# A change to a kernel

A Trainium2 kernel in Tile. Each change is traced through the code before it is run; then its result is given, and at the end why.

## The inputs

From the reference program:

~~~python
kernel_name = 'mk_cond_resid_d1_seqx_r2_0a40cd'
_drawn_inputs = setup_inputs
def setup_inputs(seed: int=0):
    np.random.seed(seed)
    _w = jnp.asarray
    def _rec_inputs():
        import jax
        import jax.numpy as jnp
        _rk = jax.random.key(seed)
        x = -0.000125 + 0.9999 * jax.random.normal(jax.random.fold_in(_rk, 1), (8, 512, 512), jnp.float32)
        _lenS = 512 - jax.random.randint(jax.random.fold_in(_rk, 7), (8,), 0, max(1, 512 // 4) + 1, jnp.int32)
        _lenS2 = 512 - jax.random.randint(jax.random.fold_in(_rk, 8), (8,), 0, max(1, 512 // 4) + 1, jnp.int32)
        cond_1024 = -0.00493535 + 1.00056 * jax.random.normal(jax.random.fold_in(_rk, 11), (8, 512), jnp.float32)
        return (x, cond_1024)
    x, cond_1024 = _rec_inputs()
    def _L0_cond_setup():
        import jax, jax.numpy as jnp
        import numpy as np
        INPUT_DIM = 512
        LATENT_DIM = 512
        key = jax.random.key(seed)
        ks = jax.random.split(key, 8)
        B, T = (64, 256)
        concat_dim = INPUT_DIM + LATENT_DIM
        s = lambda fan_in: 1.0 / np.sqrt(fan_in)
        return {'x': jax.random.normal(ks[0], (B, T, INPUT_DIM), dtype=jnp.float32), 'h0': jax.random.normal(ks[1], (B, LATENT_DIM), dtype=jnp.float32), 'w_W': jax.random.uniform(ks[2], (concat_dim, 2 * LATENT_DIM), jnp.float32, -s(concat_dim), s(concat_dim)), 'w_b': jax.random.uniform(ks[3], (2 * LATENT_DIM,), jnp.float32, -s(concat_dim), s(concat_dim)), 'wx_W': jax.random.uniform(ks[4], (INPUT_DIM, LATENT_DIM), jnp.float32, -s(INPUT_DIM), s(INPUT_DIM)), 'wx_b': jax.random.uniform(ks[5], (LATENT_DIM,), jnp.float32, -s(INPUT_DIM), s(INPUT_DIM)), 'wh_W': jax.random.uniform(ks[6], (LATENT_DIM, LATENT_DIM), jnp.float32, -s(LATENT_DIM), s(LATENT_DIM)), 'wh_b': jax.random.uniform(ks[7], (LATENT_DIM,), jnp.float32, -s(LATENT_DIM), s(LATENT_DIM))}
    _L0_cond_all = _L0_cond_setup()
    _L0_cond_in = {k: v for k, v in _L0_cond_all.items() if k in ('w_W', 'w_b', 'wx_W', 'wx_b', 'wh_W', 'wh_b')}
    del _L0_cond_all
    return {'x': x, 'cond_1024': cond_1024, 'L0_cond_w_W': _L0_cond_in['w_W'], 'L0_cond_w_b': _L0_cond_in['w_b'], 'L0_cond_wx_W': _L0_cond_in['wx_W'], 'L0_cond_wx_b': _L0_cond_in['wx_b'], 'L0_cond_wh_W': _L0_cond_in['wh_W'], 'L0_cond_wh_b': _L0_cond_in['wh_b']}
def setup_inputs(seed=0):
    import zlib
    import numpy as np
    out = dict(_drawn_inputs(seed))
    spreads = {}
    factors = {'L0_cond_w_b': 25.789, 'L0_cond_wx_b': 2.765, 'L0_cond_wh_b': 5.617}
    for name, (base, spread) in spreads.items():
        noise = np.random.default_rng([zlib.crc32(name.encode()), seed]).standard_normal(out[name].shape)
        drawn = base * np.exp(spread * noise) if base else spread * noise
        out[name] = jnp.asarray(drawn.astype(out[name].dtype))
    for name, factor in factors.items():
        out[name] = (out[name] * factor).astype(out[name].dtype)
    return out
~~~

## The kernel

This version passes the check below.

~~~python
from contextlib import ExitStack
import concourse.bass as bass
import concourse.tile as tile
from concourse import mybir
from concourse._compat import with_exitstack
F32 = mybir.dt.float32
BF16 = mybir.dt.bfloat16
AF = mybir.ActivationFunctionType
ALU = mybir.AluOpType
PSUM = bass.MemoryType.PSUM
P = 128
NQ = 4
GS = 4
B = 8
HU = 64
DVE_FILL = 23
IDLE = 4
LAST = 4
SYNC = mybir.DependencyInfo(mybir.DependencyClass.Sync, mybir.DependencyReason.DATA)
ORDER = "A0 A1 A2 A3 D0 D1 D2 D3 H2 H3"
FIRST = "A0 x A1 x A2 x A3 D0 D1 D2 D3 H0 H1 H2 H3"
BANKS = {"A": 256, "D": 128, "H": 64}
HALF = 192
WIDE = 384
SUMS = ((2,), (2,), (2, 1), (2, 1), (1,), (1, 3), (3,), (3, 3))
Q01, Q23 = slice(0, 64), slice(64, 128)
COLS = slice(64, 448)
SC = slice(128, 512)
XP = {"A": slice(0, 256), "X": slice(256, 384), "D": slice(384, 512), "H": slice(512, 576)}
@with_exitstack
def tile_cond_rnn_residual(
    ctx: ExitStack,
    tc: tile.TileContext,
    x: bass.AP,
    xh: bass.AP,
    wx_d: bass.AP,
    wa_d: bass.AP,
    wd_d: bass.AP,
    wd3_d: bass.AP,
    bias_d: bass.AP,
    out: bass.AP,
    TC: int,
):
    nc = tc.nc
    NCH = x.shape[0]
    T = NCH * TC
    NG = T // GS
    const = ctx.enter_context(tc.tile_pool(name="const", bufs=1))
    xin_p = ctx.enter_context(tc.tile_pool(name="xin", bufs=4))
    out_p = ctx.enter_context(tc.tile_pool(name="outp", bufs=3))
    work = ctx.enter_context(tc.tile_pool(name="work", bufs=4))
    psum = ctx.enter_context(tc.tile_pool(name="psum", bufs=1, space=PSUM))
    xins = {}
    NX = NQ * TC * B // 2
    head = const.tile([P, NX + NQ * B], F32, name="head")
    nc.scalar.dma_start(out=head, in_=xh)
    hin = head[:, NX:].rearrange("p (k b) -> p k b", k=NQ)
    def load_x(c, half=slice(0, 2)):
        if c < NCH:
            if c not in xins:
                xins[c] = xin_p.tile([P, 2, NQ, TC * B // 2], F32, tag="xin", name=f"xin_{c}")
            nc.sync.dma_start(
                out=xins[c][:, half], in_=x[c].rearrange("p (e k n) -> p e k n", e=2, k=NQ)[:, half]
            )
    def x_of(c, k, t, n):
        e, t = divmod(t, TC // 2)
        if c == 0 and e == 0:
            first = head[:, :NX].rearrange("p (k n) -> p k n", k=NQ)
            return first[:, k, t * B : (t + n) * B]
        return xins[c][:, e, k, t * B : (t + n) * B]
    rows4 = const.tile([P, 512], F32, name="rows4")
    nc.vector.memset(rows4, 0.0)
    nc.scalar.dma_start(out=rows4[0:128:32], in_=bias_d)
    wx = const.tile([P, NQ, NQ, 384], F32, name="wx")
    for k in range(NQ):
        nc.sync.dma_start(out=wx[:, k], in_=wx_d[k])
    wa = const.tile([P, NQ, NQ, 256], F32, name="wa")
    for k in range(NQ):
        nc.sync.dma_start(out=wa[:, k], in_=wa_d[k])
    wd = const.tile([P, NQ, NQ, 128], F32, name="wd")
    nc.sync.dma_start(out=wd[:, :3], in_=wd_d)
    nc.sync.dma_start(out=wd[:, 3], in_=wd3_d)
    load_x(0, 1)
    def pair(n, name, rows, slots):
        return const.tile([P, 2, rows, slots], F32, name=name).rearrange("p c n s -> p n c s")
    NH = 2 * GS
    hT = [[pair(n, f"hT{n}{i}", 32, 3) for i in range(NH)] for n in "AB"]
    md0 = [[pair(n, f"md0{n}{i}", 32, m) for i in range(2)] for n, m in (("A", 2), ("B", 3))]
    md1 = [[pair(n, f"md1{n}{i}", 32, m) for i in range(2)] for n, m in (("A", 2), ("B", 3))]
    hd0 = [[pair(n, f"hd0{n}{i}", B, 3) for i in range(2)] for n in "AB"]
    zeros = const.tile([P, 512], F32, name="zeros")
    nc.vector.memset(zeros, 0.0)
    none = const.tile([P, 128], BF16, name="none")
    nc.vector.memset(none, 0.0)
    ones = const.tile([P, NQ, 32], F32, name="ones")
    nc.vector.memset(ones, 0.0)
    for j in range(NQ):
        nc.vector.memset(ones[32 * j : 32 * j + 1, j], 1.0)
    nc.scalar.activation(const.tile([P, 1], F32, name="table"), zeros[:, :1], AF.Sigmoid)
    for n, t_ in enumerate(hd0[0] + hd0[1] + md0[0] + md0[1] + hT[0] + hT[1] + md1[1]):
        (nc.vector if n < DVE_FILL else nc.gpsimd).memset(t_, 0.0)
    for t_ in md0[1]:
        nc.gpsimd.memset(t_[:, :, :, 1], 1.0)
    for t_ in hd0[0] + hd0[1]:
        nc.gpsimd.memset(t_[:, :, :, 1], -1.0)
    idle = const.tile([P, IDLE], F32, name="idle")
    tw = [const.tile([P, 2, 2, WIDE], F32, name=f"tw{n}") for n in range(4)]
    sx = [[const.tile([P, 2, GS * B], F32, name=f"sx{n}{q}") for q in range(2)] for n in range(4)]
    step_bias = const.tile([P, HALF], F32, name="stepbias")
    xs = [const.tile([P, 576], F32, name=f"xs{n}") for n in range(2)]
    u2 = const.tile([P, WIDE], F32, name="u2")
    u3 = const.tile([P, WIDE], F32, name="u3")
    both = const.tile([P, WIDE], F32, name="both")
    def state(hf, i, slot=2):
        s = i % GS
        return hT[hf][i % NH][:, B * s : B * s + B, :, slot]
    ctx.enter_context(tc.manual_schedule())
    banks = [
        {n: psum.tile([P, w], F32, name=f"{n}{q}") for n, w in BANKS.items()}
        for q in range(2)
    ]
    xps = [psum.tile([P, 512], F32, name=f"xp{q}") for q in range(2)]
    def mm(out_, lhsT, rhs, start=False):
        nc.tensor.matmul(
            out_, lhsT, rhs, start=start, stop=False, skip_group_check=True
        )
    for t_ in list(banks[0].values()) + list(banks[1].values()):
        mm(t_, none, none[:, :1].broadcast_to([P, t_.shape[1]]), start=True)
    def warm():
        mm(xps[1], zeros[:, :128], zeros)
    mm(xps[1], zeros[:, :128], zeros, start=True)
    warm()
    mm(xps[0], ones.rearrange("p j m -> p (j m)"), rows4, start=True)
    bias = const.tile([P, 512], F32, name="bias")
    nc.vector.tensor_copy(bias, xps[0])
    for t_ in xs:
        nc.gpsimd.memset(t_[:, :64], 0.0)
        nc.gpsimd.tensor_copy(t_[:, 64:128], bias[:, :64])
        nc.gpsimd.tensor_copy(t_[:, 512:], bias[:, 448:])
    for hf in range(2):
        for slot in (0, 2):
            nc.vector.tensor_copy(
                state(hf, 0, slot), hin[:, 2 * hf : 2 * hf + 2].rearrange("p c b -> p b c")
            )
    written = {}
    def act(key, out_, in_, func, **kw):
        inst = nc.scalar.activation(out_, in_, func, **kw).ins
        if key in written:
            tc.declare_no_dep(inst, written[key], reason="ordered through VectorE")
        written[key] = inst
        return inst
    def seed(g):
        nc.scalar.copy(xps[g % 2][:, COLS], bias[:, COLS])
    def prefill(g):
        c, t0 = divmod(g * GS, TC)
        for k in range(NQ):
            for j in range(NQ):
                mm(
                    xps[g % 2][32 * j : 32 * j + 32, 64:448],
                    x_of(c, k, t0, GS),
                    wx[:, k, j, :],
                )
            yield
    def prefill_two():
        yield from prefill(2)
        yield from prefill(3)
    def source(g, c0, c1):
        return xs[g % 2][:, c0:c1] if g else xps[0][:, c0 - 64 : c1 - 64]
    def spread(g, names):
        for n in names:
            skip = 64 if n == "A" and not g else 0
            nc.scalar.copy(banks[g % 2][n][:, skip:], source(g, XP[n].start + skip, XP[n].stop))
    def turn_x(g, e):
        c0 = XP["X"].start + 32 * e
        nc.vector.transpose(md1[e // 2][g % 2][:, :, e % 2, 1 + e // 2], source(g, c0, c0 + 32))
    def wx_of(kh, nh):
        return wx[:, 2 * kh : 2 * kh + 2, 2 * nh : 2 * nh + 2]
    def x_half(o, n, kh):
        return x_of(o // 2, slice(2 * kh, 2 * kh + 2), 8 * (o % 2) + GS * n, GS)
    def weight_sum(n, k=slice(0, 2), j=slice(0, 2)):
        a, b = [
            (wx_of(0, 1), wx_of(0, 0)),
            (wx_of(1, 1), tw[0]),
            (wx_of(1, 1), wx_of(0, 1)),
            (wx_of(1, 0), tw[1]),
        ][n]
        at = (slice(0, P), k, j)
        nc.vector.tensor_tensor(tw[n][at], a[at], b[at], ALU.subtract)
    def x_sum(o, n):
        t_ = [q[o % 2] for q in sx]
        a, b, op = [
            (x_half(o, 1, 0), x_half(o, 1, 1), ALU.add),
            (t_[0], x_half(o, 0, 0), ALU.subtract),
            (x_half(o, 0, 0), x_half(o, 1, 0), ALU.subtract),
            (x_half(o, 0, 1), t_[1], ALU.subtract),
        ][n]
        nc.gpsimd.tensor_tensor(t_[n], a, b, op)
    def products(o):
        t_ = [q[o % 2] for q in sx]
        p1 = (0, x_half(o, 0, 0), wx_of(0, 0))
        p2 = (0, x_half(o, 0, 1), wx_of(1, 0))
        p3 = (0, t_[3], wx_of(1, 1))
        p4 = (1, x_half(o, 1, 1), tw[3])
        p6 = (0, t_[1], tw[1])
        p7 = (1, t_[2], tw[2])
        def pair(left, right, k, c0=0, c1=WIDE):
            for j in range(NQ):
                bank, lhs, rhs = left if j < 2 else right
                mm(
                    xps[bank][32 * j : 32 * j + 32, COLS.start + c0 : COLS.start + c1],
                    lhs[:, k],
                    rhs[:, k, j % 2, c0:c1],
                    start=right is p7 and k == 0 and j >= 2,
                )
        def shared(k):
            for j in range(NQ):
                c0 = HALF * (1 - j // 2)
                mm(
                    xps[j // 2][32 * j : 32 * j + 32, COLS.start : COLS.start + HALF],
                    t_[0][:, k],
                    tw[0][:, k, j % 2, c0 : c0 + HALF],
                )
        pair(p1, p7, 0)
        yield
        pair(p1, p7, 1)
        yield
        pair(p2, p6, 0)
        yield
        pair(p2, p6, 1)
        yield
        pair(p4, p3, 0, 0, 288)
        yield
        pair(p4, p3, 0, 288)
        shared(0)
        yield
        shared(1)
        pair(p4, p3, 1, 0, 96)
        yield
        pair(p4, p3, 1, 96)
        yield
    def take(it, n=None):
        while n is None or n > 0:
            if next(it, it) is it:
                return
            n = None if n is None else n - 1
    def x_side():
        for o in range(2, NG // 2):
            yield from products(o)
    seed(1)
    take(prefill(0))
    warm()
    later = x_side()
    first = {1: prefill(1), 2: prefill_two()}
    weight_sum(0)
    spread(0, "HDA")
    for e in range(NQ):
        turn_x(0, e)
    pool_done = {}
    summed = []
    for i in range(T):
        g, s = divmod(i, GS)
        c, t = divmod(i, TC)
        ps = banks[g % 2]
        if t == 0 and c > 0:
            load_x(c + 3)
        if t == 0:
            ot = out_p.tile([P, TC, NQ, B], F32, tag="ot", name=f"ot_{c}")
        for n in (ORDER if i else FIRST).split():
            if n == "x":
                take(first[1], 1)
                continue
            bank, k = n[0], int(n[1])
            hs = hT[k // 2][i % NH][:, :, k % 2, 2]
            to, w_ = {
                "A": (ps["A"], wa) if k < 2 else (ps["A"][:, 64:], wa[:, :, :, 64:]),
                "D": (ps["D"], wd),
                "H": (ps["H"], wa[:, :, :, :64]),
            }[bank]
            if bank == "A" and i == 0:
                to, w_ = xps[0][:, :HALF], wa[:, :, :, 64:]
            for j in range(NQ):
                mm(to[32 * j : 32 * j + 32, :], hs, w_[:, k, j])
        if 1 <= i < 4:
            take(first[2], 2 if i == 3 else 3)
        else:
            take(later if i else first[1], 1)
        rows = slice(B * s, B * s + B)
        def scan(c_, out_, d0, d1):
            return nc.vector.tensor_tensor_scan(
                *[t_[:, :, c_].rearrange("p n c s -> p (n c s)") for t_ in (out_, d0, d1)],
                0.0,
                ALU.mult,
                ALU.add,
            ).ins
        pa = ps["A"][:, HU:] if i else xps[0][:, :HALF]
        raw = {
            "h": (pa[:, :HU], ps["H"]),
            "z": (pa[:, HU : 2 * HU], ps["D"][:, :HU]),
            "r": (pa[:, 2 * HU :], ps["D"][:, HU:]),
        }
        def turned(n, hf):
            t_ = work.tile([P, 2, 32], F32, tag=f"t{n}{hf}", name=f"t{n}{hf}_{i}")
            inst = nc.vector.transpose(t_.rearrange("p c n -> p (c n)"), raw[n][hf]).ins
            return t_[:, :, rows], inst
        r_done = [None, None]
        h_done = [None, None]
        def turn_r(hf):
            tr, _ = turned("r", hf)
            r_done[hf] = act(
                ("r", hf, g % 2, s),
                md0[hf][g % 2][:, rows, :, 1 + hf].rearrange("p n c -> p c n"),
                tr,
                AF.Sigmoid,
            )
        def turn_h(hf):
            inst = nc.vector.transpose(
                md1[hf][g % 2][:, :, :, hf].rearrange("p n c -> p c n"), raw["h"][hf]
            ).ins
            h_done[hf] = inst
            if hf == 0 and i + 1 - NH in pool_done:
                tc.add_manual_dep(inst, pool_done[i + 1 - NH].name, SYNC)
        def turn_z(hf):
            tz, _ = turned("z", hf)
            inst = nc.vector.memset(idle[:, IDLE - 2 + hf : IDLE - 1 + hf], 0.0).ins
            tc.add_manual_dep(inst, h_done[hf].name, SYNC)
            act(
                ("zc", hf, i % 2),
                hd0[hf][i % 2][:, :, :, 2].rearrange("p n c -> p c n"),
                tz,
                AF.Sigmoid,
                scale=-1.0,
            )
        def turn_part():
            nc.vector.transpose(md1[1][g % 2][:, :, :, 0].rearrange("p n c -> p c n"), ps["A"][:, :HU])
        ms = [
            work.tile([P, 2, B, 2 + hf], F32, tag=f"m{hf}", name=f"m{hf}_{i}").rearrange("p c n s -> p n c s")
            for hf in range(2)
        ]
        def memory(hf, q):
            c_ = slice(q, q + 1)
            scan(c_, ms[hf], md0[hf][g % 2][:, rows], md1[hf][g % 2][:, rows])
            act(("n", hf, q, i % NH), state(hf, i, 1)[:, :, c_], ms[hf][:, :, c_, 1 + hf], AF.Tanh)
        def update(hf, q):
            s1 = (i + 1) % GS
            new = hT[hf][(i + 1) % NH][:, B * s1 : B * s1 + B]
            return scan(slice(q, q + 1), new, hd0[hf][i % 2], hT[hf][i % NH][:, rows])
        turn_r(0)
        turn_h(0)
        turn_z(0)
        memory(0, 0)
        memory(0, 1)
        if i:
            turn_part()
        turn_r(1)
        update(0, 0)
        turn_h(1)
        turn_z(1)
        if i == 0:
            seed(2)
        memory(1, 0)
        update(0, 1)
        if i == T - 1:
            nc.gpsimd.tensor_tensor(
                ot[:, t, :2, :].rearrange("p c n -> p n c"),
                x_of(c, slice(0, 2), t, 1).rearrange("p c n -> p n c"),
                state(0, T),
                ALU.add,
            )
        memory(1, 1)
        update(1, 0)
        update(1, 1)
        for hf in range(2):
            act(("h", hf, (i + 1) % NH), state(hf, i + 1, 0), state(hf, i + 1), AF.Copy)
        if i < 3:
            load_x(i + 1)
        o, u = divmod(i, 2 * GS)
        nxt, two = o + 1 < NG // 2, o + 2 < NG // 2
        if i == 0:
            nc.scalar.copy(xs[1][:, SC], xps[1][:, COLS])
            spread(1, "H")
            turn_x(1, 0)
        add_ = nc.vector.tensor_tensor
        if u == 3 and o and nxt:
            add_(xs[0][Q23, SC], xps[0][Q23, COLS], both[Q23], ALU.add)
        elif u == 7 and two:
            nc.vector.tensor_copy(xs[0][Q01, SC], xps[0][Q01, COLS])
        elif u == 0 and o and nxt:
            add_(u3[Q23], xps[1][Q23, COLS], u2[Q23], ALU.add)
        ahead = 2 * o + (1 if u < 3 else 2 if u < 7 else 3)
        if ahead < NG:
            turn_x(ahead, (u + 1) % GS)
        lo = slice(COLS.start, COLS.start + HALF)
        if u == 0:
            spread(2 * o + 1, "D")
            if o and nxt:
                nc.scalar.copy(xps[0][Q01, lo], step_bias[Q01])
                nc.scalar.copy(xps[1][Q23, lo], step_bias[Q23])
        elif u == 1:
            spread(2 * o + 1, "A")
            if o == 0:
                seed(3)
        elif u == 2:
            if o == 0:
                nc.scalar.copy(xs[0][:, SC], xps[0][:, COLS])
            elif nxt:
                nc.scalar.copy(both[Q23, HALF:], xps[0][Q01, lo])
                nc.vector.tensor_copy(both[Q23, :HALF], xps[1][Q23, lo])
            if two:
                nc.scalar.copy(xps[0][Q01, COLS], bias[Q01, COLS])
        elif u == 3:
            if o == 0:
                nc.scalar.copy(xs[1][:, SC], xps[1][:, COLS])
            if two:
                x_sum(o + 2, 2)
        elif u == 4 and nxt:
            if o:
                add_(xs[1][Q01, SC], xps[1][Q01, COLS], u3[Q23], ALU.add)
            spread(2 * o + 2, "A")
            if two:
                x_sum(o + 2, 0)
        elif u == 5 and nxt:
            if o:
                add_(xs[1][Q23, SC], u3[Q23], both[Q23], ALU.add)
            if two:
                nc.scalar.copy(xps[0][Q23, COLS], xps[0][Q01, COLS])
                x_sum(o + 2, 1)
            spread(2 * o + 2, "D")
        elif u == 6 and nxt:
            spread(2 * o + 2, "H")
            if two:
                nc.vector.memset(xps[1][Q01, COLS], 0.0)
                x_sum(o + 2, 3)
        elif u == 7 and nxt:
            if two:
                nc.scalar.copy(u2[Q23], xps[0][Q23, COLS])
            spread(2 * o + 3, "H")
        if i < len(SUMS):
            for n in SUMS[i]:
                weight_sum(n, *divmod(summed.count(n), 2))
                summed.append(n)
        if i == 4:
            for to, c_ in ((Q01, slice(256, 448)), (Q23, slice(64, 256))):
                nc.vector.tensor_tensor(step_bias[to], bias[Q23, c_], bias[Q01, c_], ALU.subtract)
        for n in range(IDLE - 2):
            nc.vector.memset(idle[:, n : n + 1], 0.0)
        def add(hf, engine):
            return engine.tensor_tensor(
                ot[:, t, 2 * hf : 2 * hf + 2, :].rearrange("p c n -> p n c"),
                x_of(c, slice(2 * hf, 2 * hf + 2), t, 1).rearrange("p c n -> p n c"),
                state(hf, i + 1),
                ALU.add,
            ).ins
        def store(t0):
            n = NQ * B
            nc.sync.dma_start(
                out=out[c][:, n * t0 : n * (t + 1)],
                in_=ot[:, t0 : t + 1].rearrange("p t k b -> p (t k b)"),
            )
        if i == T - 1:
            add(1, nc.vector)
            store(TC - LAST)
            continue
        for hf in (1, 0):
            pool_done[i + 1] = add(hf, nc.gpsimd)
        if c == NCH - 1:
            if t == TC - LAST - 1:
                store(0)
        elif t == TC - 1:
            store(0)
            xins.pop(c)
_OUTS = [((8, 512, 512), "float32")]
def kernel(**inputs):
    import numpy as _np
    import concourse.bacc as _bacc
    import concourse.tile as _tile
    from concourse import mybir as _mybir
    from concourse.bass_utils import run_bass_kernel_spmd as _run
    f = {k: _np.ascontiguousarray(v) for k, v in inputs.items()}
    x = f["x"]
    Bn, T, D = x.shape
    TC = 16
    NCH = T // TC
    c_ = _np.ascontiguousarray
    def units(a):
        a = a.reshape((4, 4, 32) + a.shape[1:])
        a = _np.moveaxis(a, 1, 2)
        return a.reshape((128, 4) + a.shape[3:])
    w, wxm, whm = f["L0_cond_w_W"], f["L0_cond_wx_W"], f["L0_cond_wh_W"]
    wb_, wxb, whb = f["L0_cond_w_b"], f["L0_cond_wx_b"], f["L0_cond_wh_b"]
    def quads(a):
        return a.reshape(-1, 4, 128)
    def cat(*parts):
        return _np.concatenate([quads(a)[:, :, u] for a, u in parts], 2)
    half_a, half_b, both = slice(0, 64), slice(64, 128), slice(0, 128)
    r, z = w[:, :512], w[:, 512:]
    def chunks(a):
        return c_(units(a).swapaxes(0, 1))
    wx_d = chunks(cat((z[:D], half_a), (r[:D], half_a), (wxm, both), (z[:D], half_b), (r[:D], half_b)))
    wa_d = chunks(cat((whm, half_b), (whm, half_a), (z[D:], half_a), (r[D:], half_a)))
    wd = units(cat((z[D:], half_b), (r[D:], half_b)))
    wd_d, wd3_d = c_(wd[:, :3]), c_(wd[:, 3])
    rb, zb = wb_[:512], wb_[512:]
    bias_d = c_(
        cat((whb, half_a), (zb, half_a), (rb, half_a), (wxb, both), (zb, half_b), (rb, half_b), (whb, half_b))[0]
    )
    xd = units(_np.moveaxis(x, 2, 0))
    xd = xd.reshape(128, 4, Bn, NCH, 2, TC // 2).transpose(3, 0, 4, 1, 5, 2)
    xd = c_(xd).reshape(NCH, 128, 4 * TC * Bn)
    h0 = units(f["cond_1024"].T).reshape(128, 4 * Bn)
    xh_d = c_(_np.concatenate([xd[0, :, : 2 * TC * Bn], h0], 1))
    nc = _bacc.Bacc("TRN2", target_bir_lowering=False, num_devices=1)
    arrays, args = {}, []
    for name, a in (
        ("x", xd), ("xh", xh_d), ("wx", wx_d), ("wa", wa_d), ("wd", wd_d), ("wd3", wd3_d), ("bias", bias_d),
    ):
        arrays[f"in_{name}_dram"] = a
        args.append(
            nc.dram_tensor(f"in_{name}_dram", a.shape, _mybir.dt.from_np(a.dtype), kind="ExternalInput").ap()
        )
    args.append(nc.dram_tensor("out_0_dram", xd.shape, _mybir.dt.float32, kind="ExternalOutput").ap())
    with _tile.TileContext(nc) as tc:
        tile_cond_rnn_residual(tc, *args, TC)
    o = _run(nc, [arrays], core_ids=[0]).results[0]["out_0_dram"]
    o = o.reshape(NCH, 4, 32, TC, 4, Bn).transpose(5, 0, 3, 1, 4, 2)
    return c_(o).reshape(Bn, T, D)
~~~

## The check

Each version is built for the chip and then run in the instruction-level simulator with its race detector on. The run must end, and the outputs must be finite and agree with the reference within bounds. A version can fail by a data race, a semaphore race, a deadlock, NaN or inf, wrong values, a read of memory that it has not written, or a refusal by the build. The simulator fills memory that was never written with NaN and refuses most reads of bytes that still belong to an earlier tile. Tile gives a tile its slot at its first write; tiles of one tag take their slots in the order in which the code first writes them, while other ready work may be reordered; a deadlock over slots is found when the kernel is built.

## Change 1, to the kernel above

~~~diff
--- before.py
+++ after.py
@@ -210,7 +210,7 @@
                     xps[bank][32 * j : 32 * j + 32, COLS.start + c0 : COLS.start + c1],
                     lhs[:, k],
                     rhs[:, k, j % 2, c0:c1],
-                    start=right is p7 and k == 0 and j >= 2,
+                    start=right is p7 and k == 0 and c0 == 0 and j >= 2,
                 )
         def shared(k):
             for j in range(NQ):
@@ -220,24 +220,28 @@
                     t_[0][:, k],
                     tw[0][:, k, j % 2, c0 : c0 + HALF],
                 )
-        pair(p1, p7, 0)
-        yield
-        pair(p1, p7, 1)
+        pair(p1, p7, 0, 0, 128)
+        if o > 2:
+            yield
+        pair(p1, p7, 0, 128)
+        pair(p1, p7, 1, 0, 64)
+        yield
+        pair(p1, p7, 1, 64)
         yield
         pair(p2, p6, 0)
         yield
         pair(p2, p6, 1)
         yield
-        pair(p4, p3, 0, 0, 288)
-        yield
-        pair(p4, p3, 0, 288)
+        pair(p4, p3, 0, 0, 320)
+        yield
+        pair(p4, p3, 0, 320)
         shared(0)
+        pair(p4, p3, 1, 0, 64)
         yield
         shared(1)
-        pair(p4, p3, 1, 0, 96)
-        yield
-        pair(p4, p3, 1, 96)
-        yield
+        pair(p4, p3, 1, 64, 192)
+        yield
+        pair(p4, p3, 1, 192)
     def take(it, n=None):
         while n is None or n > 0:
             if next(it, it) is it:
@@ -293,20 +297,15 @@
                 ALU.add,
             ).ins
         pa = ps["A"][:, HU:] if i else xps[0][:, :HALF]
-        raw = {
-            "h": (pa[:, :HU], ps["H"]),
-            "z": (pa[:, HU : 2 * HU], ps["D"][:, :HU]),
-            "r": (pa[:, 2 * HU :], ps["D"][:, HU:]),
-        }
+        raw = {"h": (pa[:, :HU], ps["H"]), "z": (pa[:, HU : 2 * HU],), "r": (pa[:, 2 * HU :],)}
         def turned(n, hf):
             t_ = work.tile([P, 2, 32], F32, tag=f"t{n}{hf}", name=f"t{n}{hf}_{i}")
             inst = nc.vector.transpose(t_.rearrange("p c n -> p (c n)"), raw[n][hf]).ins
             return t_[:, :, rows], inst
-        r_done = [None, None]
         h_done = [None, None]
         def turn_r(hf):
             tr, _ = turned("r", hf)
-            r_done[hf] = act(
+            act(
                 ("r", hf, g % 2, s),
                 md0[hf][g % 2][:, rows, :, 1 + hf].rearrange("p n c -> p c n"),
                 tr,
@@ -319,10 +318,7 @@
             h_done[hf] = inst
             if hf == 0 and i + 1 - NH in pool_done:
                 tc.add_manual_dep(inst, pool_done[i + 1 - NH].name, SYNC)
-        def turn_z(hf):
-            tz, _ = turned("z", hf)
-            inst = nc.vector.memset(idle[:, IDLE - 2 + hf : IDLE - 1 + hf], 0.0).ins
-            tc.add_manual_dep(inst, h_done[hf].name, SYNC)
+        def sigma_z(hf, tz):
             act(
                 ("zc", hf, i % 2),
                 hd0[hf][i % 2][:, :, :, 2].rearrange("p n c -> p c n"),
@@ -330,6 +326,23 @@
                 AF.Sigmoid,
                 scale=-1.0,
             )
+        def settle(hf):
+            inst = nc.vector.memset(idle[:, IDLE - 2 + hf : IDLE - 1 + hf], 0.0).ins
+            tc.add_manual_dep(inst, h_done[hf].name, SYNC)
+        def turn_z(hf):
+            tz, _ = turned("z", hf)
+            settle(hf)
+            sigma_z(hf, tz)
+        def turn_rz():
+            t_ = work.tile([P, 4, 32], F32, tag="trz", name=f"trz_{i}")
+            nc.vector.transpose(t_.rearrange("p c n -> p (c n)"), ps["D"])
+            act(
+                ("r", 1, g % 2, s),
+                md0[1][g % 2][:, rows, :, 2].rearrange("p n c -> p c n"),
+                t_[:, 2:, rows],
+                AF.Sigmoid,
+            )
+            sigma_z(1, t_[:, :2, rows])
         def turn_part():
             nc.vector.transpose(md1[1][g % 2][:, :, :, 0].rearrange("p n c -> p c n"), ps["A"][:, :HU])
         ms = [
@@ -351,14 +364,14 @@
         memory(0, 1)
         if i:
             turn_part()
-        turn_r(1)
+        turn_rz()
         update(0, 0)
         turn_h(1)
-        turn_z(1)
+        update(0, 1)
+        settle(1)
         if i == 0:
             seed(2)
         memory(1, 0)
-        update(0, 1)
         if i == T - 1:
             nc.gpsimd.tensor_tensor(
                 ot[:, t, :2, :].rearrange("p c n -> p n c"),
@@ -407,10 +420,11 @@
                 nc.vector.tensor_copy(both[Q23, :HALF], xps[1][Q23, lo])
             if two:
                 nc.scalar.copy(xps[0][Q01, COLS], bias[Q01, COLS])
+                if o:
+                    x_sum(o + 2, 2)
         elif u == 3:
             if o == 0:
                 nc.scalar.copy(xs[1][:, SC], xps[1][:, COLS])
-            if two:
                 x_sum(o + 2, 2)
         elif u == 4 and nxt:
             if o:
~~~

### Trace

1. Hunks, in order.
 - `pair`: `start` gains `c0 == 0`. This touches the `has_written` bits of `xps[1]`, partitions 64-127.
 - `products`: column cuts and yields are regrouped, the first yield depends on `o > 2`, and the last chunk has none.
 - `raw`: the second entries of "z" and "r" go, and so does `r_done`.
 - `turn_z` is split into `settle` and `sigma_z`. New `turn_rz` has tag "trz", [P,4,32], and reads `ps["D"]`.
 - Step order: `turn_rz()`, `update(0,0)`, `turn_h(1)`, `update(0,1)`, `settle(1)`, `memory(1,0)`.
 - `x_sum(o+2, 2)` moves from u=3 to u=2 when `o` is nonzero.

2. Is every column of every product still issued once?
 - p1/p7 k=0: 0-128, 128-384. k=1: 0-64, 64-384.
 - p2/p6: both k whole.
 - p4/p3 k=0: 0-320, 320-384. k=1: 0-64, 64-192, 192-384.
 - `shared` runs for k=0 and k=1.
 No gap or overlap.

3. At which step does each chunk fall? `later` is first taken at i=4.
 - For o=2 the opening yield is skipped, so i=4 issues p1/p7 k=0 whole plus k=1 0-64.
 - i=5 issues k=1 64-384. i=6 and 7 issue p2/p6. i=8 issues p4/p3 0-320.
 - i=9 issues 320-384, `shared(0)` and k=1 0-64. i=10 issues `shared(1)` and 64-192.
 - i=11 issues 192-384, then falls into `products(3)`, issues p1/p7 k=0 0-128, and yields at `if o > 2`.
 - i=12 issues 128-384 and k=1 0-64; i=13 the rest.
 The period stays eight steps. The one real move is the opening piece, from u=4 to u=3.

4. Can the early p1 piece at i=11 overwrite something still needed? It writes `xps[0]`, partitions 0-63, columns 64-192. At i=10 (o=1, u=2), after `shared(1)`, `nc.scalar.copy(both[Q23, HALF:], xps[0][Q01, lo])` takes the old sum. Then `nc.scalar.copy(xps[0][Q01, COLS], bias[Q01, COLS])` reseeds. Both precede the i=11 matmul in the code, and Tile orders the accesses. The u=3 add reads `xps[0][Q23, COLS]`, which p1 does not touch. The seed survives only where bits are set: `ones` with `start=True` set all 512 columns on all partitions, and no later start names this bank.

5. Can the early p7 piece clear a live group? It targets `xps[1]`, partitions 64-127. The last value there is read at i=10 by `nc.vector.tensor_copy(both[Q23, :HALF], xps[1][Q23, lo])`. The live p4 group in the same bank is in partitions 0-63 and is read at u=4. The Trainium skill's PSUM page says a first matmul clears the bank only over the 32-partition quadrants it writes, so p4 keeps its bits.

6. Is one start enough for the split k=0? j=2 and j=3 each carry it with c0=0 on their own quadrant. Bits of columns 64-191 become set and the rest clear. The 128-384 piece has `start=False` and meets clear bits, so it overwrites the stale step sums. k=1 0-64 comes after k=0 0-128 and adds; k=1 64-384 comes after both. Without the new term, c0=128 would have restarted the bank and lost the first piece's bits; `c0 == 0` prevents that. At u=0 step_bias is written where bits are set, and `shared` adds.

7. Is the copy at u=5, `xps[0][Q23, COLS]` from `xps[0][Q01, COLS]`, still bias plus full p1? i=5 and i=13 end p1 before it, and p2 starts at u=6. At u=7, `u2` and `xs[0][Q01]` follow p2/p6. At u=0, `u3` reads finished p7. At u=4, `xps[1][Q01]` follows the last p4 piece at u=3. The memset at u=6 comes before p4 at u=0.

8. Who writes p7's operands before the earlier read?
 - `x_sum(2,2)` runs at i=3 under `if o == 0` and is read at i=4.
 - `x_sum(3,2)` runs at i=10 under `if o` and is read at i=11, from chunk 1, requested at i=0.
 - At a middle trip, o=20 u=2 writes `sx[2][0]` for 22, read at u=3. The previous user of that buffer, products(20), finished p7 long before.
 - Last: o=61 has `two` true, so products(63) is fed at u=2. For o=62 `two` is false, and the generator ends at its u=3, which `take` accepts.
 - `tw[2]` k=1 is now read at i=4; SUMS gives index 2 at i=0,1,2,3, all four parts.
 - `tw[1]` is complete at i=5 for i=6-7. `tw[3]` is complete at i=7 for i=8.

9. Does `turn_rz` select the right halves? `ps["D"]` is [128,128] with z in 0-63 and r in 64-127, as the removed slices say. The block transpose keeps four column blocks, so `t_[:, 2:, rows]` is r and `t_[:, :2, rows]` is z. Both are [P,2,8] and match the destinations; slot 2 equals the former `1 + hf`. D0-D3 are issued before it at every i, including FIRST at i=0. A spread into D in the same step goes to the other parity. It has one PSUM input and an fp32 SBUF output. Tag "trz" takes 4×512 bytes, while "tr1" and "tz1" gave back 4×256 bytes each.

10. Does removing `raw` entries leave a caller? `turn_r` and `turn_z` are called with 0 only, and `turn_h(1)` still has its "h" entry. `r_done` has no other printed reader.

11. `declare_no_dep` drops the write-after-write edge between zc(i-2) and zc(i), half 1. Is there another path? `update(1, q)` at i-2 read that buffer after the activation. The "trz" transpose at i is a later VectorE instruction, and the Sigmoid waits for its output. The r key repeats after eight steps, with `memory(1, q)` between. The order therefore runs through VectorE as before, although the transpose is now earlier in the step. The reader-to-writer edge is not removed.

12. Does the new order starve or race `update(0,1)`? It reads `hd0[0]` and the Tanh result of `memory(0,1)`, both earlier in the code. It writes `hT[0][(i+1)%8]`, whose Pool reader is waited for through `pool_done[i+1-NH]` in `turn_h(0)`, still ahead. At i=T-1 the Pool add of `state(0, T)` still follows both half-0 updates. `settle(1)` waits for `h_done[1]`, set by `turn_h(1)` just before, and precedes `memory(1,0)`. The VectorE page warns that its drain does not order a same-engine read; here the wait for `h_done[1]` sits before the scan. ScalarE has Tanh n0, r1, zc1; none needs a later VectorE result, so no cycle forms.

13. At i=0, `seed(2)` overwrites `xps[0]` after all three half-0 transposes of it. `turn_rz` reads bank D, so it is not affected.

14. Weighing: no fault remains. The riskiest new access is the p7 start at u=3 on `xps[1]` partitions 64-127. It is closed by the u=2 `tensor_copy` into `both` and by the `c0 == 0` term. The residue of doubt is in Tile's handling of waits around the wider transpose with the dropped edges. The forecast is a pass.

Verdict before the run: it passes the check (chance of passing: 90 in 100).

### Result

The version passed the check. It also gave the right result on a Trainium2 chip.

## Why change 1 passed

A near version read memory that it had not written, or went out of bounds:

~~~text
RuntimeError: Attempt to read data for sbuf tensor sx21_172 (id: 54) accessed memory that's uninitialized
~~~

From that version to this one:

~~~diff
--- before.py
+++ after.py
@@ -421,8 +421,9 @@
             if two:
                 nc.scalar.copy(xps[0][Q01, COLS], bias[Q01, COLS])
+                if o:
+                    x_sum(o + 2, 2)
         elif u == 3:
             if o == 0:
                 nc.scalar.copy(xs[1][:, SC], xps[1][:, COLS])
-            if two:
                 x_sum(o + 2, 2)
         elif u == 4 and nxt:
~~~

`products(3)` now opens one step sooner. At i=11 (o=1, u=3), `take(later, 1)` ends `products(2)`, then issues `pair(p1, p7, 0, 0, 128)` and stops at `if o > 2: yield`. p7's stationary operand is `t_[2]`, here `sx[2][1]`, the tile named `sx21`.

The near version called `x_sum(o + 2, 2)` at u=3, in code after that step's matmuls. For o=1 this is the first write of `sx21`, so the i=11 matmul read a tile with no write before it. The message names that tile, `sx21_172`, as uninitialized.

This version makes the call at u=2 when `o` is nonzero. `sx21` is thus written at i=10 and read at i=11, and Tile sees a write before the read. For o=0 the call stays at u=3: `products(2)` first runs at i=4, its opening yield is skipped, and it reads `sx20`, written at i=3.

The rule comes from the code and the message: code order decides which write a read follows, and Tile by itself draws no dependency from a read to a write that stands later. The early restart of `xps[1]` is kept sound by `c0 == 0` and by the copy into `both` at u=2.

The trace in hindsight. The forecast was right. Step 8 decided it: `sx[2][1]` is written at i=10 and read at i=11, the very pair that the near version broke. Step 14 ranks the `xps[1]` restart as riskier, yet step 8 had already closed the operand.

Step 3 is false in "The one real move is the opening piece". p1/p7 k=1 columns 0-64 move from u=5 to u=4. Of p4/p3, k=0 288-320 moves from u=1 to u=0, k=1 0-64 from u=2 to u=1, and k=1 96-192 from u=3 to u=2. Step 8 checks the first through `tw[2]`.

The pass settles, for the simulator, step 14's doubt on waits around the wider transpose; the chip run gave the right result too.

To carry over. When chunks of a software-pipelined matmul generator are regrouped, find the new step of each operand's first read and check that its producing call stands earlier in code order, separately for the first trip and for the first use of each alternate buffer.
